# A change to a kernel

A Trainium2 kernel in raw Bass. Each change is traced through the code before it is run; then its result is given, and at the end why.

## The inputs

From the reference program:

~~~python
kernel_name = 'mk_gnn_preln_d2_gnn_r8_53c5c5'
~~~

The reference program's inputs, by name, type and shape:

~~~text
x: float32 [12500, 64]
src: int32 [412500]
dst: int32 [412500]
edge_type_65: int32 [412500]
L1_gnn_W: float32 [2, 65, 64, 64]
L1_gnn_root: float32 [2, 64, 64]
L1_gnn_bias: float32 [2, 64]
L1_gnn_res_W: float32 [2, 64, 64]
L1_gnn_res_b: float32 [2, 64]
~~~

## The kernel

This version passes the check below. Parts that the changes do not touch are left out, as marked.

~~~python
import concourse.bass as bass
from concourse import mybir
from collections import namedtuple
from contextlib import ExitStack
P = 128
W = P // 2
Turn = namedtuple("Turn", "s m n u v y s_half n_half h_half loads gathers then")
class Chain:
    def __init__(self, eng, sem):
        self.eng, self.sem, self.n, self.base = eng, sem, 0, 0
    def __call__(self, ins, wait_alone=None):
        self.n += 1
# ... lines 13 to 18 left out
        self.before, self.per = self.n, per
        self.base, self.n = i * per + self.before, 0
    def leave(self, rounds):
        assert self.n == self.per, (self.n, self.per)
# ... lines 23 to 27 left out
def gnn_kernel(nc, N, E, R, D, x, src, dst, etype, rel_W, root, bias, res_W, res_b,
# ... lines 29 to 32 left out
    S = NB
# ... lines 34 to 36 left out
    NBK = TAILS[-1] + 1
# ... lines 38 to 40 left out
    K = T // J
# ... lines 42 to 45 left out
    CH = -(-(ET + 2 * T) // P)
    ETP = CH * P
    RUN = P + 1
    RX = R + 2
    YW = RX * D
    BANK = 512
    YC = -(-YW // BANK)
# ... lines 53 to 56 left out
    KS = K - 3
    BODY = (1, 0, 1, 1, 1, 1, 0, 1, 1, 1)
    BG, BH = sum(BODY), len(BODY)
    BODIES = (NBK - 5) // (BG + BH)
    LEAVE = NBK - 3 - BODIES * (BG + BH)
    LAST = LEAVE // 2 - (1 - LEAVE // 2 % 2)
    Q = 1 + BODIES * BG + LAST
    NH = NBK - 1 - Q
    ALONE = NH - 1 - BODIES * BH - LAST
    ND = P // 2
    CC = 8
# ... lines 68 to 76 stand in the diff
    assert T == J * K and S % 2 == 0 and NBK * P * RX < 1 << 24
    assert FC * NBK <= BANK and N + OFF < FAR_SRC and Q % 2 == 0 and ALONE in range(4)
    HP_WORDS = NBK * 3 * D // 2
    XTRA = max(2 * GB * P, HP_WORDS + Q * T - 3 * ETP)
    HP0 = 3 * ETP + XTRA - HP_WORDS
    CELLS = (FULL + (1 if REST else 0) + 1) * P
    ctx = ExitStack()
    with ctx:
        def sb(name, shape, dt):
            return ctx.enter_context(nc.sbuf_tensor(name, shape, dt))
# ... lines 87 to 92 left out
                   for l in range(2)]
        key_row = nc.dram_tensor("key_row", [1 + ETP, P], f32, kind="Internal").ap()
        dump = nc.dram_tensor("dump", [P, 2, 16], f32, kind="Internal").ap()
        y_rows = [t.rearrange("(n r) d -> n (r d)", r=RX) for t in y_table]
        x_sb = sb("x_sb", [P, NBK, D], f32)
        edges = sb("edges", [P, 3 * ETP + XTRA], i32)
        src_i = edges[:, 0:ETP]
        extra = edges[:, ETP:ETP + XTRA]
# ... lines 101 to 107 stand in the diff
        onehot = sb("onehot", [P, J, K, W], f32)
        w_raw = sb("w_raw", [P, YW], f32)
        ystage = sb("ystage", [P, 2, SG * BANK], f32)
        w_parts = sb("w_parts", [P, 3, YW], bf16)
        agg_t = sb("agg_t", [P, 2, 2 * P], f32)
        brow = sb("brow", [1, 3 * D], f32)
        ones = sb("ones", [1, P], f32)
        idx_st = sb("idx_st", [P, 2 * J, K], i32)
# ... lines 116 to 141 left out
        nrm = sb("nrm", [P, 4, NE], f32)
# ... lines 143 to 145 left out
        over = sb("over", [P, NH], bf16)
        def flat(t):
            return t[:, :, :].rearrange("p a b -> p (a b)") if len(t.shape) == 3 \
                else t[:, :, :, :].rearrange("p a b c -> p (a b c)")
        w_scr = flat(w_parts).bitcast(f32)
        parts_of = [w_parts[:, :, :],
                    scr[:, 0:3 * YW // 2].bitcast(bf16).rearrange("p (a n) -> p a n", a=3)]
        raw = {"src": w_scr[:, 0:ETP].bitcast(i32), "type": w_sb[:, :].bitcast(i32),
               "dst": scr[:, 0:ETP].bitcast(i32),
               "next": pair_i[:, :], "run": key_col[:, :].bitcast(i32)}
        f_src, f_pair = w_scr[:, 0:ETP], w_sb[:, :]
        f_rel, f_key = scr[:, ETP:2 * ETP], w_raw[:, 0:ETP]
        in_win = flat(rows)[:, 0:ETP // 2].bitcast(bf16)
        ordered = flat(onehot)[:, 0:ETP // 2].bitcast(bf16)
        run_short = flat(ystage)[:, 0:ETP // 2].bitcast(bf16)
        src_lo = key_col[:, 0:ET].bitcast(bf16).rearrange("p (t b) -> p t b", b=2)
        src_hi = pair_i[:, 0:ET].bitcast(bf16).rearrange("p (t b) -> p t b", b=2)
        src_bits = w_raw[:, 0:ETP].bitcast(i32)
        lo_half = w_scr[:, ETP:ETP + ET // K * SIGNS]
        signs_sb = flat(rows)[:, ETP // 2:ETP // 2 + NBK]
        diff = flat(rows)[:, ETP // 2 + P:ETP // 2 + 2 * P]
        hist_oh = flat(ystage).bitcast(bf16)[:, 0:4 * K * P].rearrange("p (a k n) -> p a k n", a=2, k=K)
# ... lines 168 to 173 left out
        same = w_raw[:, KR * P:].bitcast(bf16)[:, 0:KS * 3 * P].rearrange("p (k n) -> p k n", k=KS)
        if ETP >= 2 * KR * P:
# ... lines 176 to 178 left out
        key_b.append(w_raw[:, 0:KR * P])
        HT0 = max(ETP + ET // K * SIGNS, 2 * QB * D)
# ... lines 181 to 183 left out
        def t_buf(n):
            t_at[0] += n
            assert t_at[0] <= 3 * YW // 2
# ... lines 187 to 191 left out
        head_cnt, head_sum = t_buf(NBK), t_buf(P)
        tau = t_buf(NBK).bitcast(i32)
        below_f, start_i = t_buf(GB), t_buf(GB * GROUPS).bitcast(i32)
        node_i, tau_base = upper[:, 0:NBK].bitcast(i32), t_buf(NBK)
        rows_at = extra[:, 0:2 * GB * P].rearrange("p (v k e) -> p v k e", v=2, k=GB)
        head_oh_lo = flat(ystage)[:, 0:CH * P // 2].bitcast(bf16).rearrange("p (c n) -> p c n", c=CH)
        head_oh_hi = flat(ystage)[:, CH * P // 2:CH * (P + NE) // 2].bitcast(bf16)\
            .rearrange("p (c n) -> p c n", c=CH)
# ... lines 200 to 211 stand in the diff
        slot_i, slot_lo, slot_hi = (small[:, k * D:(k + 1) * D].bitcast(i32) for k in (6, 7, 8))
        node_lo = flat(rr)[:, 0:2 * D].bitcast(bf16).rearrange("p (v c b) -> p v c b", v=2, b=2)
        node_hi = flat(rr)[:, 2 * D:4 * D].bitcast(bf16).rearrange("p (v c b) -> p v c b", v=2, b=2)
        RC, OC = J * K * (D + 1), J * K * W
        odd_home = (w_raw[:, :], w_scr, w_scr)
        assert RC + OC <= YW
        def rows_of(l, u):
            if u == 0 or ROOM[l] == J:
# ... lines 220 to 228 left out
        def g_buf(n):
            g_at[0] += n
            return flat(onehot)[:, g_at[0] - n:g_at[0]]
# ... lines 232 to 240 left out
        cells_of = {name: nc.dram_tensor(f"{name}_cells", [CELLS], i32, kind="Internal").ap()
                    for name in ("src", "dst")}
        slot_table = nc.dram_tensor("slot_table", [GROUPS * GB * P, 2 * D], i32, kind="Internal").ap()
        col_table = nc.dram_tensor("col_table", [2, P, ETP], i32, kind="Internal").ap()
# ... lines 245 to 250 left out
        deg_ps = pb("deg_ps")
        hist_ps = [(y_ps[0], y_ps[1]), (signs_ps, deg_ps)]
# ... lines 253 to 277 left out
        g_idx_ready = sem("g_idx_ready")
        g_turned = sem("g_turned")
        g_eq_ready = sem("g_eq_ready")
        g_gathered = [sem(f"g_gathered{k}") for k in range(4)]
        g_rows_ready = sem("g_rows_ready")
        g_summed = sem("g_summed")
        g_new_ready = sem("g_new_ready")
        block_loaded = [sem(f"block_loaded{l}") for l in range(3)]
# ... lines 286 to 292 stand in the diff
        tr_done = sem("tr_done")
        tr_read = sem("tr_read")
        src_read = sem("src_read")
        f_ready = {k: sem(f"{k}_f") for k in ("src", "rel", "key", "pair")}
        key_saved = sem("key_saved")
        hist_ready = sem("hist_ready")
        hist_done = sem("hist_done")
        signs_ready = sem("signs_ready")
# ... lines 301 to 314 left out
        w_ready = [sem(f"w_ready{l}") for l in range(2)]
# ... lines 316 to 337 left out
        HEAD = P - OFF % P
# ... lines 339 to 342 left out
        assert XF + 2 + (XR > 0) == NBK and YG == 3
        def y_cols(c):
            return min(BANK, YW - c * BANK)
        def group_cols(g):
            return min(SG * BANK, YW - g * SG * BANK)
        Y_AFTER = ((), (0, 1), range(2, YG))
        def turns_from(i, s, m, kinds, then):
            out = []
            for k, gathers in enumerate(kinds):
                n = s + m
                out.append(Turn(s=i * BG + s, m=i * BH + m, n=i * (BG + BH) + n, u=s % 2, v=m % 2, y=n % 2,
                                s_half=i * (BG // 2) + s // 2, n_half=i * ((BG + BH) // 2) + n // 2,
                                h_half=i * ((BG + BH) // 2) + (n - 1) // 2, loads=i * (BH // 2) + (m + 1) // 2 + 1,
                                gathers=gathers, then=kinds[k + 1] if k + 1 < len(kinds) else then))
                s, m = s + gathers, m + 1
            return out
        def body_turns(i):
            return turns_from(i, 1, 1, BODY, BODY[0])
        FIRST = turns_from(0, 0, 0, (1,), BODY[0] if BODIES else 1)[0]
        LEAVING = turns_from(0, 1 + BODIES * BG, 1 + BODIES * BH, (1,) + (0,) * ALONE + (1,) * (LAST - 1), 0)
        def spread_root_at(n):
            return 2 * n + 2
# ... lines 365 to 368 left out
        def _(sp):
            def load_weights(l):
                wv = w_raw[:, :].rearrange("d (r k) -> d r k", k=D)
                for half in (0, D):
                    sp.dma_start(wv[half:half + D, 0:R, :], rel_W[l].rearrange("r d k -> d r k"))\
                      .then_inc(w_loaded[l], 16)
                    sp.dma_start(wv[half:half + D, R, :], root[l]).then_inc(w_loaded[l], 16)
                    sp.dma_start(wv[half:half + D, R + 1, :], res_W[l]).then_inc(w_loaded[l], 16)
# ... lines 377 to 393 left out
            for to, of in ((iota_f, iota_row), (pcol, part_col), (tbase, tile_base), (ident, ident_in),
                           (diff, step_diff)):
                sp.dma_start(to if to is diff else to[:, :], of).then_inc(loaded["consts"], 16)
# ... lines 397 to 405 left out
            for name, of in (("src", src), ("dst", dst)):
                to = cells_of[name]
                sp.dma_start(to[0:FULL * P].rearrange("(p c) -> p c", p=P),
                             of[0:FULL * P].rearrange("(p c) -> p c", p=P)).then_inc(cells_saved, 16)
                if REST:
                    sp.dma_start(to[FULL * P:E].rearrange("(p c) -> p c", p=1),
                                 of[FULL * P:E].rearrange("(p c) -> p c", p=1)).then_inc(cells_saved, 16)
                sp.wait_ge(far_filled, 1)
                sp.dma_start(to[E:CELLS].rearrange("(p c) -> p c", p=1), rows_at[0:1, 0, :, :]
# ... lines 415 to 417 left out
            sp.dma_start(key_row[1:1 + ETP, :].rearrange("(c p) e -> p c e", p=P),
                         f_key.rearrange("p (c e) -> p c e", e=P)).then_inc(key_saved, 16)
            sp.dma_start(key_row[0:1, :], f_key[P - 1:P, ETP - P:ETP]).then_inc(key_saved, 16)
            def save_slots(g):
                n = min(GB, NH - g * GB)
                sp.wait_ge(slots_landed[g % 2], 32 * (sum(min(GB, NH - k * GB) for k in range(g % 2, g + 1, 2))))
# ... lines 424 to 431 left out
            def load_keys(m, j):
                of = key_row[m * K:m * K + KR, :] if isinstance(m, int) else key_row[bass.ds(m * K, KR), :]
# ... lines 434 to 438 left out
            def load_rr(l, s, par):
                sp.dma_start(rr[:, par, :], y_rows[l - 1][bass.ds(s * P, P), R * D:YW])\
                  .then_inc(rr_loaded[l][par], 16)
            def save_y(l, s, u, parts=range(YG), at=None):
                at = s if at is None else at
                for g in parts:
                    slot = (YG * u + g) % 2
                    wait_alone(sp, y_read[l], s * YC + min(g * SG + SG, YC) + 1)
                    sp.dma_start(y_rows[l][bass.ds(at * P, P), g * SG * BANK:g * SG * BANK + group_cols(g)],
# ... lines 448 to 454 left out
            with sp.If(in_windows == 1):
                sp.wait_ge(tr_done, 3 * TG)
                sp.wait_ge(key_saved, 32)
                load_weights(0)
                sp.wait_ge(tr_read, 4 * TG)
                for a, of in enumerate((key_col.bitcast(i32), pair_i)):
                    sp.dma_start(col_table[a], of).then_inc(cols_saved, 16)
                for slot in range(2):
                    sp.dma_start(dump[:, slot, :], ystage[:, slot, 0:16]).then_inc(y_saved[0][slot], 16)
                for v in range(2):
# ... lines 465 to 472 stand in the diff
                        load_slots(now.m + 2, now.v)
                    if now is not FIRST:
                        save_y(0, now.n - 1, 1 - now.y, at=now.m + Q)
                    if now.gathers:
                        save_y(0, now.n, now.y, at=now.s)
                sp_turn(FIRST)
                if BODIES:
                    with sp.Fori(0, BODIES) as i:
# ... lines 481 to 486 stand in the diff
                    sp.dma_start(to, col_table[a]).then_inc(cols_back, 16)
                for j in range(J - 1):
                    load_keys(j, j)
                save_y(0, NH + Q - 1, (NH + Q - 1) % 2, at=NH + Q)
                save_y(0, NH + Q, (NH + Q) % 2, at=Q)
                for l in (1, 2):
                    if l < 2:
                        for slot in range(2):
                            sp.dma_start(dump[:, slot, :], ystage[:, slot, 0:16]).then_inc(y_saved[l][slot], 16)
                    if l >= 1:
# ... lines 497 to 499 left out
                        sp.dma_start(rr[:, 0, :], y_rows[l - 1][0:P, R * D:YW]).then_inc(rr_loaded[l][0], 16)
                    if l == 1:
                        sp.wait_ge(w_ready[1], 1)
# ... lines 503 to 526 left out
            with sp.Else():
                sp.wait_ge(key_saved, 32)
                load_weights(0)
# ... lines 530 to 537 left out
                for kind in range(4):
                    def load_edges(t, rows_n):
                        for a, of in enumerate((src, dst, etype)):
                            col_of = of[bass.ds(t * P, rows_n)] if not isinstance(t, int) else \
# ... lines 542 to 557 left out
                    if l >= 1:
                        sp.dma_start(rr[:, 0, :], y_rows[l - 1][0:P, R * D:YW]).then_inc(rr_loaded[l][0], 16)
                    sp.wait_ge(tile_through, kind * (TILES + 1) + TILES + 1)
                    def load_block(s):
                        wait_alone(sp, block_read[l], s + 1)
                        sp.dma_start(g_block, sums_table[kind][bass.ds(s * P, P), :] if not isinstance(s, int)
# ... lines 564 to 580 left out
                    if l < 2:
                        all_y_saved(l)
                        if l == 0:
                            load_weights(1)
                            load_biases(1)
            for b0, b1, finished in ((2, S - 2, S - 1), (S - 2, XF + 2, NBK + 1)):
                sp.wait_ge(h_ready[2], finished)
                at = HEAD + (b0 - 2) * P
                sp.dma_start(out[at:at + (b1 - b0) * P, :].rearrange("(b p) d -> p b d", p=P), x_sb[:, b0:b1, :])\
# ... lines 590 to 595 left out
        def _(pool):
            c0 = FULL // P * P
            for name, value in (("src", NBK * P - OFF), ("dst", -1), ("type", -1), ("next", 1 << 20),
                                ("run", 1 << 20)):
                pool.memset(raw[name][:, (c0 - P if name == "run" else c0):ETP], value).then_inc(fill, 1)
# ... lines 601 to 607 left out
            pool.memset(flat(ystage), 0.0).then_inc(fill, 1)
            pool.memset(ones_col[:, :], 1.0).then_inc(fill, 1)
            pool.memset(flat(agg_t), 0.0).then_inc(fill, 1)
# ... lines 611 to 618 left out
            def nodes_of(g):
                return node_f[:, Q + 1 + g * GB:min(Q + 1 + g * GB + GB, NBK)]
            def members(g):
                return min(GB, NH - g * GB)
            def landed_of(g):
                return sum(members(k) for k in range(g % 2, g + 1, 2))
            def gather_heads(g):
                for k in range(members(g)):
                    b = Q + 1 + g * GB + k
# ... lines 628 to 631 left out
            def find_starts(g):
                n = members(g)
                pool.wait_ge(row_landed[g % 2], 16 * landed_of(g))
                at = rows_at[:, g % 2, 0:n, :]
                at_f = at.bitcast(f32)
                todo(pool.tensor_copy(at_f, at))
# ... lines 638 to 643 left out
                first = tau_base[:, Q + 1 + g * GB:Q + 1 + g * GB + n]
                todo(pool.tensor_tensor(first, first, at_f[:, :, 0:1].rearrange("p k e -> p (k e)"), ALU.add))
                todo(pool.tensor_copy(start_i[:, g * GB:g * GB + n], first))
# ... lines 647 to 675 left out
            pool.memset(flat(rows), 1.0).then_inc(rows_centred, 1)
# ... lines 677 to 679 left out
            with pool.If(in_windows == 1):
                for l in range(3):
# ... lines 682 to 697 left out
                    with pool.Fori(0, S // 2 - 1 if l else Q // 2) as i:
# ... lines 699 to 706 left out
            with pool.Else():
                for kind in range(4):
                    sums, top = (pair_table, NB * P * R - 1) if kind == 0 else (sums_table[kind], NBK * P - 1)
                    def gather(to, table, idx, top=None):
                        more = {} if top is None else {"bounds_check": top, "oob_is_err": False}
                        pool.indirect_dma_start(out=to, out_offset=None, in_=table,
                                                in_offset=bass.IndirectOffsetOnAxis(ap=idx, axis=0), **more)\
                            .then_inc(g_gathered[kind], 16)
                    def add_tile(t):
# ... lines 716 to 721 left out
                        wait_alone(pool, g_new_ready, kind * TILES + t + 1)
# ... lines 723 to 742 left out
        def _(act):
# ... lines 744 to 746 left out
            def turn(a, to):
                for g in range(TG):
# ... lines 749 to 751 left out
                    nc.scalar.activation(to[:, c0:c1], y_ps[n % 2][:, 0:c1 - c0], ACT.Copy)\
# ... lines 753 to 757 left out
            nc.scalar.activation(head_cnt, sums_ps[0][:, 0:NBK], ACT.Copy).then_inc(heads_copied, 1)
            act.wait_ge(heads_summed, 2)
            nc.scalar.activation(head_sum[0:NBK, :], sums_ps[1][0:NBK, 0:P], ACT.Copy).then_inc(heads_copied, 1)
            act.wait_ge(heads_summed, 3)
            nc.scalar.activation(tau, sums_ps[0][:, 0:NBK], ACT.Copy).then_inc(tau_ready, 1)
            nc.scalar.activation(tau_base, sums_ps[0][:, 0:NBK], ACT.Copy, scale=float(P)).then_inc(tau_ready, 1)
# ... lines 764 to 779 left out
            root_of(1, nrm[:, 0, 0:NBK], nrm[:, 0, 0:NBK], bias=eps[:, :])
            root_of(2, nrm[:, 1, 0:NBK], nrm[:, 1, 0:NBK])
            def stage(l, s, u, j):
                q0 = s * T + j * K
                idx = pair_i if l else src_i
                of = idx[:, q0:q0 + K] if isinstance(s, int) else idx[:, bass.ds(q0, K)]
                nc.scalar.activation(idx_of(l, u, j), of, ACT.Copy).then_inc(idx_staged[l], 1)
            def read_sums(l, s, par):
                act.wait_ge(agg_done[l], s * J + ROOM[l])
                act.wait_ge(block_done[l], s + 1)
                nc.scalar.activation(agg_t[0:D + 1, par, :], sums_ps[par][0:D + 1, 0:2 * P], ACT.Copy)\
                  .then_inc(sums_read[l], 1)
            def copy_hT(l, s, v=0):
                act.wait_ge(hT_done[l], s + 1 + 1)
                nc.scalar.activation(hT[:, v, :, :].rearrange("p a n -> p (a n)"), t_ps[:, 0:2 * P], ACT.Copy)\
                  .then_inc(hT_ready[l], 1)
            def emit_y(l, s, u, i, parts=range(YG), copied=False):
                for g in parts:
# ... lines 798 to 801 left out
                    for c in range(g * SG, min(g * SG + SG, YC)):
                        act.wait_ge(y_done[l], s * YC + c + 1)
                        o = (c - g * SG) * BANK
                        nc.scalar.activation(ystage[:, n % 2, o:o + y_cols(c)],
                                             y_ps[c % 2][:, 0:y_cols(c)], ACT.Copy).then_inc(y_read[l], 1)
            act.wait_ge(flag_ready, 1)
            in_windows = act.value_load(flag[0:1, 0:1], min_val=0, max_val=1)
            with act.If(in_windows == 1):
# ... lines 810 to 818 stand in the diff
                    root_of(n, col[:, 2:3], mv[:, 1:2], bias=eps[:, :])
                act.wait_ge(agg_done[0], J)
                for j in range(J):
                    stage(0, 0, 0, j)
                nc.scalar.activation(tick[:, 0:1], eps[:, :], ACT.Copy).then_inc(sums_read[0], 1)
                nc.scalar.activation(col[:, 3:4], eps[:, :], ACT.Copy).then_inc(y_read[0], 1)
                turn(2, key_col)
                turn(3, pair_i)
                def cast_rows():
                    for a in range(3):
                        for n, (b0, b1) in enumerate(block_parts):
                            if a:
                                act.wait_ge(rest_ready, PARTS + (a - 1) * PARTS + n + 1)
                            elif HP0 + b1 * 3 * D // 2 > ETP + XTRA:
                                act.wait_ge(cols_saved, 32)
                            nc.scalar.activation(h_cols[:, b0:b1, a * D:(a + 1) * D], xc[:, b0:b1, :], ACT.Copy)\
                              .then_inc(part_ready, 1)
                def act_turn(now):
                    root = spread_root_at(now.n)
                    if now.gathers:
                        read_sums(0, now.s, 1 - now.u)
                        if not isinstance(now.s, int) or now.s + 1 < Q:
                            for j in range(J):
                                stage(0, now.s + 1, 1 - now.u, j)
                    if now is FIRST:
# ... lines 844 to 856 stand in the diff
                    deg_root(root + (3 if now.gathers else 1))
                    if now is not FIRST:
                        emit_y(0, now.n - 1, 1 - now.y, now.h_half, copied=True)
                    if now.gathers:
                        emit_y(0, now.n, now.y, now.n_half, copied=True)
                act_turn(FIRST)
                if BODIES:
                    with act.Fori(0, BODIES) as i:
# ... lines 865 to 868 left out
                n, root = Q + NH, spread_root_at(Q + NH)
                read_sums(0, Q, 1)
                spread_root(root)
                deg_root(root + 1)
                copy_hT(0, n - 1, (n - 1) % 2)
                spread_root(root + 2)
# ... lines 875 to 877 left out
                for l in (1, 2):
# ... lines 879 to 883 left out
                    nc.scalar.activation(tick[:, l:l + 1], eps[:, :], ACT.Copy).then_inc(sums_read[l], 1)
                    if l < 2:
                        nc.scalar.activation(col[:, 3:4], eps[:, :], ACT.Copy).then_inc(y_read[l], 1)
                    def act_step(i, u, last=False):
                        s = i * 2 + u
                        more = not isinstance(s, int) or s + ahead < S
# ... lines 890 to 911 left out
            with act.Else():
                for l in range(2):
                    nc.scalar.activation(col[:, 3:4], eps[:, :], ACT.Copy).then_inc(y_read[l], 1)
# ... lines 915 to 925 left out
        def _(pe):
# ... lines 927 to 977 left out
            nc.tensor.matmul(block_ps[0:1, 0:NH], ones_col[:, :], over[:, :], start=True, stop=True)\
# ... lines 979 to 1007 left out
            def turn_block(l, s, par, first=True):
                width = D + 1 if l == 0 else D
                pe.wait_ge(sums_read[l], s + 2 if first else s + 1)
                pe.wait_ge(block_read[l], s + 1)
                halves = ([(1 - par, 0)] if first else []) + [(par, P)]
# ... lines 1013 to 1018 left out
            with pe.If(in_windows == 1):
# ... lines 1020 to 1025 left out
                def add_tiles(s, u, j, half, k0, k1):
                    if k0 == 0:
# ... lines 1028 to 1031 left out
                        pe.wait_ge(gathered[0][u][j], half * (16 * K) + 16 * K)
# ... lines 1033 to 1035 left out
                                               onehot_of(0, u)[:, j, k, :], start=False, stop=False)
                    if k1 == K:
                        if j == J - 1:
                            ins = clear_sums(u, D + 1, start=False, stop=True)
                        ins.then_inc(agg_done[0], 1)
                def turn_slots(m):
                    wait_alone(pe, slots_used, m + 1)
                    for half in (0, D):
# ... lines 1044 to 1063 stand in the diff
                    for b in range(b0, b1):
                        ins = nc.tensor.matmul(block_ps[:, 0:3 * D],
                                               counts.rearrange("p (n h) -> p h n", h=NBK)[:, b, :], h_cols[:, b, :],
                                               start=b == 0, stop=b == NBK - 1)
                    if b1 == NBK:
# ... lines 1069 to 1081 stand in the diff
                                    pe.wait_ge(applied_read, m + 1)
                            apply_part(m, NBK * at // parts, NBK * (at + 1) // parts)
                            at += 1
                            if tiles_of and at == parts // 2:
                                add_tiles(*tiles_of)
                THIRDS = [(0, 4), (4, 8), (8, K)] if K > 8 else [(0, 1), (1, 2), (2, K)]
                def pe_turn(now):
                    s, m, n, gathers = now.s, now.m, now.n, now.gathers
                    more, first = not isinstance(m, int) or m + 1 < NH, now is FIRST
                    if first:
                        for j in range(J - 1):
                            add_tiles(s, now.u, j, now.s_half, 0, K)
                        pe.wait_ge(part_ready, 4 * PARTS)
                    else:
                        pe.wait_ge(y_read[0], n * YC - YC + 1)
                    count_chunk(m, 0)
                    pe.wait_ge(applied_read, m + 1)
                    if gathers:
# ... lines 1100 to 1106 stand in the diff
                            if not first:
                                pe.wait_ge(hT_ready[0], n)
                            turn_h(0, n)
                        if gathers and k <= 6 and not first:
                            add_tiles(s, now.u, (k - 1) // 3, now.s_half, *THIRDS[(k - 1) % 3])
                    if gathers:
                        pe.wait_ge(block_read[0], s + 2)
                    if more:
                        turn_slots(m + 1)
                    ys = ([] if first else [(n - 1, 1 - now.y)]) + ([(n, now.y)] if gathers else [])
                    apply_with_y(m, ys, more, (s, now.u, J - 1, now.s_half, 0, K) if gathers else None)
                turn_slots(0)
                pe.wait_ge(tr_read, 4 * TG)
                pe_turn(FIRST)
# ... lines 1121 to 1126 left out
                n = Q + NH
                pe.wait_ge(y_read[0], n * YC - YC + 1)
                pe.wait_ge(applied_read, NH + 1)
                turn_block(0, Q, 0)
# ... lines 1131 to 1136 left out
                for l in (1, 2):
# ... lines 1138 to 1140 left out
                    if l < 2:
                        nc.tensor.transpose(t_ps[:, 0:P], ident_b[:, :], ident_b[:, :]).then_inc(hT_done[l], 1)
                        pe.wait_ge(w_ready[l], 1)
# ... lines 1144 to 1182 left out
            with pe.Else():
                for kind in range(4):
                    cols = D + 1 if kind else 1
                    def add_tile(t):
                        pe.wait_ge(g_idx_ready, kind * TILES + t + 1)
# ... lines 1188 to 1190 left out
                        pe.wait_ge(g_rows_ready, kind * TILES + t + 1)
# ... lines 1192 to 1198 left out
                    if l in (0, 1):
                        pe.wait_ge(w_ready[l], 1)
# ... lines 1201 to 1208 left out
        def _(dve):
# ... lines 1210 to 1240 left out
            for to, of, n in ((head_oh_lo, head_lo, ND), (head_oh_hi, head_hi, NE // 2)):
                ins = V.tensor_tensor(
                    to.rearrange("p c (n b) -> p c n b", b=2),
# ... lines 1244 to 1259 left out
            step(V.tensor_reduce(nrm[:, 2, 0:NBK], x_sb[:, :, :], AX.X, ALU.add))
            step(V.tensor_scalar(nrm[:, 2, 0:NBK], nrm[:, 2, 0:NBK], 1.0 / D, None, ALU.mult))
            for b0, b1 in block_parts:
                V.tensor_tensor(xc[:, b0:b1, :], x_sb[:, b0:b1, :],
                                nrm[:, 2, b0:b1].unsqueeze(2).to_broadcast([P, b1 - b0, D]), ALU.subtract)\
                 .then_inc(xc_ready, 1)
            for n, (b0, b1) in enumerate(block_parts):
                dve.wait_ge(sq_ready, n + 1)
                V.tensor_reduce(nrm[:, 0, b0:b1], sq[:, n % 2, 0:b1 - b0, :], AX.X, ALU.add).then_inc(sq_read, 1)
            dve.wait_ge(sq_read, len(block_parts))
            V.tensor_scalar(nrm[:, 0, 0:NBK], nrm[:, 0, 0:NBK], 1.0 / D, None, ALU.mult).then_inc(sq_in, 1)
# ... lines 1271 to 1288 left out
            V.tensor_scalar_max(nrm[:, 1, 0:NBK], deg_ps[:, 0:NBK], 1.0).then_inc(sq_in, 1)
            dve.wait_ge(sq_out, 2)
            step(V.tensor_tensor(nrm[:, 2, 0:NBK], nrm[:, 0, 0:NBK], nrm[:, 1, 0:NBK], ALU.mult))
            step(V.reciprocal(nrm[:, 3, 0:NBK], nrm[:, 2, 0:NBK]))
            for b0, b1 in block_parts:
                V.scalar_tensor_tensor(xc[:, b0:b1, :], xc[:, b0:b1, :], 0.0,
                                       nrm[:, 3, b0:b1].unsqueeze(2).to_broadcast([P, b1 - b0, D]),
                                       ALU.max, ALU.mult).then_inc(h0_ready, 1)
            dve.wait_ge(over_summed, 1)
            step(V.tensor_reduce(col[0:1, 0:1], block_ps[0:1, 0:NH], AX.X, ALU.add))
# ... lines 1299 to 1306 left out
            def make_onehot(l, q, j):
                dve.wait_ge(agg_done[l], q + 1)
                for k in range(K):
                    at = slice(j * K + k, j * K + k + 1)
                    to = onehot_of(l, s_par[0])[:, j, k, :]
                    if l == 0:
                        ins = V.tensor_scalar(to, iota[:, 0:W], step_rel[:, s_par[0], at], None, ALU.is_equal)
                    else:
                        ins = V.tensor_scalar(to, iota[:, 0:W], step_rel[:, s_par[0], at], step_val[:, s_par[0], at], ALU.is_equal, ALU.mult)
                ins.then_inc(onehot_ready[l], 1)
            def weigh(q, j, s):
                dve.wait_ge(key_loaded[j], s * 16 + 16)
                for k in range(K):
                    at = same[:, k, :] if k < KS else same_more[:, k - KS, :]
                    ins = V.tensor_scalar(at, key_b[j][:, k * P:(k + 3) * P],
# ... lines 1322 to 1336 left out
            def split_w(l):
                dve.wait_ge(w_loaded[l], 16 * 6)
                to = parts_of[l]
                step(V.tensor_copy(to[:, 0, :], w_raw[:, :]))
                step(V.tensor_tensor(w_raw[:, :], w_raw[:, :], to[:, 0, :], ALU.subtract))
                step(V.tensor_copy(to[:, 1, :], w_raw[:, :]))
                step(V.tensor_tensor(to[0:D, 2, :], w_raw[0:D, :], to[0:D, 1, :], ALU.subtract))
                V.tensor_copy(to[D:P, 2, :], to[D:P, 0, :]).then_inc(w_ready[l], 1)
                dve.wait_ge(w_ready[l], 1)
            def finish_block0(s):
                at = s if isinstance(s, int) else None
                xs = x_sb[:, at, :] if at is not None else x_sb[:, bass.ds(s, 1), :].rearrange("p a d -> p (a d)")
# ... lines 1349 to 1362 left out
            def finish_block(l, s, stored=False):
                at = s if isinstance(s, int) else None
                par = s % 2 if at is not None else s_par[0]
# ... lines 1366 to 1371 left out
                dve.wait_ge(rr_loaded[l][par], ((s - par) // 2 if at is not None else s_half[0]) * 16 + 16)
# ... lines 1373 to 1378 left out
                else:
                    xs = x_sb[:, at, :] if at is not None else \
# ... lines 1381 to 1389 left out
            def x_of(at):
                return x_sb[:, at, :] if isinstance(at, int) else x_sb[:, bass.ds(at, 1), :].rearrange("p a d -> p (a d)")
            def ask_deg_root(deg_ap):
                V.tensor_scalar_max(col[:, 0:1], deg_ap, 1.0).then_inc(sq_in, 1)
            def add_to_x(at, root):
                xs = x_of(at)
                dve.wait_ge(sq_out, root)
                step(V.reciprocal(col[:, 1:2], col[:, 1:2]))
                step(V.scalar_tensor_tensor(xs, agg[:, :], col[:, 1:2], xs, ALU.mult, ALU.add), wait_alone)
                step(V.bn_stats(stats[:, :], xs), wait_alone)
                V.bn_aggr(mv[:, :], stats[:, :]).then_inc(sq_in, 1)
            def norm_x(n, at, root):
                dve.wait_ge(sq_out, root)
                step(V.reciprocal(col[:, 2:3], col[:, 2:3]))
                step(V.tensor_scalar(h[:, :], x_of(at), mv[:, 0:1], col[:, 2:3], ALU.subtract, ALU.mult))
                split_h(0, n)
# ... lines 1406 to 1410 left out
            def take_counted(m):
                dve.wait_ge(applied, m + 1)
                V.tensor_reduce(agg[:, :], block_ps[:, 0:3 * D].rearrange("p (a d) -> p d a", a=3), AX.X, ALU.add)\
                 .then_inc(applied_read, 1)
                dve.wait_ge(applied_read, m + 2)
            def match_slots(m, v, loads):
                dve.wait_ge(slots_loaded[v], loads * 16)
                at = m + Q + 1
                step(V.tensor_copy(node_now[:, :], node_f[:, bass.ds(at, 1)]))
                step(V.tensor_scalar(slot_miss, slots_in[:, v, 0, :], node_now[:, :], None, ALU.is_equal, ALU.add,
                                     accum_out=edge_cnt[:, v:v + 1]))
                step(V.tensor_scalar(slot_miss, slot_miss, -float(FAR_SRC), float(FAR_SRC + OFF), ALU.mult, ALU.add))
                V.tensor_tensor(slot_src, slot_miss, slots_in[:, v, 1, :], ALU.add).then_inc(slots_used, 1)
            def split_slots(m, v):
                dve.wait_ge(slots_turned, m + 1)
                V.tensor_copy(slot_i, block_ps[:, 0:D]).then_inc(slots_read, 1)
                dve.wait_ge(slots_read, m + 1)
                step(V.tensor_single_scalar(slot_lo, slot_i, P - 1, ALU.bitwise_and))
                step(V.tensor_single_scalar(slot_hi, slot_i, 7, ALU.arith_shift_right))
# ... lines 1430 to 1445 stand in the diff
            in_windows = dve.value_load(flag[0:1, 0:1], min_val=0, max_val=1)
            with dve.If(in_windows == 1):
                for v in range(2):
                    dve.wait_ge(slots_saved[v], (GROUPS + 1 - v) // 2 * 16)
                V.tensor_copy(col[:, 0:1], eps[:, :]).then_inc(h_ready[0], 1)
                V.tensor_copy(tick[:, 3:4], eps[:, :]).then_inc(block_read[0], 1)
                V.tensor_copy(stats[:, 0:1], eps[:, :]).then_inc(applied_read, 1)
                dve.wait_ge(tr_done, 4 * TG)
                def ahead(m, s, v, u, loads, gathers):
                    match_slots(m, v, loads)
                    split_slots(m, v)
                    if gathers:
# ... lines 1458 to 1491 stand in the diff
                ahead(0, 0, 0, 0, 1, True)
                split_rows()
                split_w(0)
                dve_turn(FIRST)
                if BODIES:
                    with dve.Fori(0, BODIES) as i:
                        step.enter(i, BG * 17 + (BH - BG) * 8 + BH * 7)
                        for now in body_turns(i):
                            dve_turn(now)
# ... lines 1501 to 1507 stand in the diff
                norm_x(Q + NH, Q, spread_root_at(Q + NH) + 2)
                split_w(1)
                dve.wait_ge(cols_back, 32)
                for l in (1, 2):
                    V.tensor_copy(col[:, 0:1], eps[:, :]).then_inc(h_ready[l], 1)
                    V.tensor_copy(tick[:, 3 + l:4 + l], eps[:, :]).then_inc(block_read[l], 1)
                    with dve.Fori(0, S // 2) as i:
                        s_half[0] = i
# ... lines 1516 to 1534 left out
            with dve.Else():
# ... lines 1536 to 1544 left out
                for kind in range(4):
# ... lines 1546 to 1548 left out
                    def add_tile(t):
# ... lines 1550 to 1562 left out
                        V.tensor_copy(g_target_b, g_target.to_broadcast([P, P])).then_inc(g_idx_ready, 1)
# ... lines 1564 to 1574 left out
                        V.tensor_copy(g_rank, eps[:, :]).then_inc(g_rows_ready, 1)
                        dve.wait_ge(g_summed, kind * TILES + t + 1)
                        cols = D + 1 if kind else 1
                        V.tensor_tensor(g_new[:, 0:cols], g_old[:, 0:cols], sums_ps[1][:, 0:cols], ALU.add)\
                         .then_inc(g_new_ready, 1)
# ... lines 1580 to 1627 left out
    N, D = inputs["x"].shape
# ... lines 1629 to 1637 left out
~~~

## The check

Each version is built for the chip and then run in the instruction-level simulator with its race detector on. The run must end, and the outputs must be finite and agree with the reference within bounds. A version can fail by a data race, a semaphore race, a deadlock, NaN or inf, wrong values, a read of memory that it has not written, or a refusal by the build. The simulator fills memory that was never written with NaN and refuses most reads of bytes that still belong to an earlier tile.

## Change 1, to the kernel above

~~~diff
--- before.py
+++ after.py
@@ -68,9 +68,11 @@
     CHUNKS = ND // CC
     FILLS = 2 * CHUNKS
     FC = CC // 2
-    RING = 4
+    NEAR = 4
     NE = NBK + NBK % 2
-    EVICTS = 2 * FILLS
+    BY_DVE = ((1, 1),)
+    DVE_EVICTS = len(BY_DVE) * CHUNKS
+    ACT_EVICTS = 2 * FILLS - DVE_EVICTS
     GB = 4
     GROUPS = -(-NH // GB)
     FAR_SRC = 1 << 14
@@ -101,7 +103,7 @@
         pair_i = edges[:, ETP + XTRA:2 * ETP + XTRA]
         key_col = edges[:, 2 * ETP + XTRA:3 * ETP + XTRA].bitcast(f32)
         dst_rel = sb("dst_rel", [P, ETP], f32)
-        w_room = sb("w_room", [P, max(ETP, RING * CC * P // 2 + (RING - 1) * CC * NE // 2)], f32)
+        w_room = sb("w_room", [P, max(ETP, NEAR * CC * P // 2 + (NEAR - 1) * CC * NE // 2)], f32)
         w_sb = w_room[:, 0:ETP]
         scr = sb("scr", [P, max(2 * ETP, NBK * (D + 1), NBK * P // 2, 3 * YW // 2)], f32)
         rows = sb("rows", [P, J, K, D + 1], f32)
@@ -200,12 +202,19 @@
         assert CH * (P + NE) // 2 <= 2 * SG * BANK
         h_cols = edges[:, HP0:HP0 + HP_WORDS].bitcast(bf16).rearrange("p (h c) -> p h c", c=3 * D)
         counts = scr[:, 0:NBK * P // 2].bitcast(bf16)
-        lo_oh = [w_room[:, r * CC * P // 2:(r + 1) * CC * P // 2].bitcast(bf16)
-                 .rearrange("p (k n) -> p k n", k=CC) for r in range(RING)]
-        hi_at = RING * CC * P // 2
-        hi_oh = [(w_room[:, hi_at + r * CC * NE // 2:hi_at + (r + 1) * CC * NE // 2] if r < RING - 1 else
-                  nrm[:, :, :].rearrange("p a b -> p (a b)")).bitcast(bf16)
-                 .rearrange("p (k n) -> p k n", k=CC) for r in range(RING)]
+        LO_WORDS, HI_WORDS = CC * P // 2, CC * NE // 2
+        far_at = (CHUNKS - NEAR) * LO_WORDS
+        lo_rooms = [w_room[:, r * LO_WORDS:(r + 1) * LO_WORDS] for r in range(NEAR)] + \
+                   [w_raw[:, r * LO_WORDS:(r + 1) * LO_WORDS] for r in range(CHUNKS - NEAR)]
+        hi_rooms = [w_room[:, NEAR * LO_WORDS + r * HI_WORDS:NEAR * LO_WORDS + (r + 1) * HI_WORDS]
+                    for r in range(NEAR - 1)] + [flat(nrm)] + \
+                   [w_raw[:, far_at + r * HI_WORDS:far_at + (r + 1) * HI_WORDS] for r in range(CHUNKS - NEAR)]
+        assert (CHUNKS - NEAR) * (LO_WORDS + HI_WORDS) <= YW and 4 * NE == HI_WORDS
+        lo_oh = [room.bitcast(bf16).rearrange("p (k n) -> p k n", k=CC) for room in lo_rooms]
+        hi_oh = [room.bitcast(bf16).rearrange("p (k n) -> p k n", k=CC) for room in hi_rooms]
+        def counts_at(half, f):
+            at = half * ND + f * FC
+            return counts[:, at * NBK:(at + FC) * NBK]
         small = flat(same_more).bitcast(f32)
         slots_in = small[:, 0:4 * D].bitcast(i32).rearrange("p (v a d) -> p v a d", v=2, a=2)
         slot_miss, slot_src = small[:, 4 * D:5 * D], small[:, 5 * D:6 * D]
@@ -286,7 +295,7 @@
         slots_loaded, slots_used = edges_loaded[0:2], padded
         slots_turned, slots_read = g_turned, g_idx_ready
         hist_oh_ready, hist_put = g_eq_ready, g_summed
-        hist_by_act = g_rows_ready
+        hist_by_act, hist_by_dve = g_rows_ready, g_idx_ready
         applied, applied_read = tile_through, sums_zeroed
         cols_back = sums_saved[0]
         ident_ready = sem("ident_ready")
@@ -465,8 +474,6 @@
                     sp.wait_ge(slots_saved[v], (GROUPS + 1 - v) // 2 * 16)
                 for m in range(2):
                     load_slots(m, m)
-                sp.wait_ge(w_ready[0], 1)
-                load_weights(1)
                 def sp_turn(now):
                     if not isinstance(now.m, int) or now.m + 2 < NH:
                         wait_alone(sp, slots_used, now.m + 1)
@@ -481,6 +488,9 @@
                         for now in body_turns(i):
                             sp_turn(now)
                 for now in LEAVING:
+                    if now.m == NH - 1:
+                        sp.wait_ge(hist_put, NH * FILLS)
+                        load_weights(1)
                     sp_turn(now)
                 sp.wait_ge(applied, NH)
                 for a, to in enumerate((key_col.bitcast(i32), pair_i)):
@@ -810,9 +820,9 @@
                 def read_back(m, f):
                     act.wait_ge(hist_put, m * FILLS + f + 1)
                     for half in range(2):
-                        nc.scalar.activation(
-                            counts[:, (half * ND + f * FC) * NBK:(half * ND + f * FC + FC) * NBK],
-                            hist_ps[f % 2][half][:, 0:FC * NBK], ACT.Copy).then_inc(hist_by_act, 1)
+                        if (f % 2, half) not in BY_DVE:
+                            nc.scalar.activation(counts_at(half, f), hist_ps[f % 2][half][:, 0:FC * NBK], ACT.Copy)\
+                              .then_inc(hist_by_act, 1)
                 def deg_root(n):
                     root_of(n, col[:, 1:2], col[:, 0:1])
                 def spread_root(n):
@@ -844,13 +854,13 @@
                         cast_rows()
                     for f in range(FILLS):
                         read_back(now.m, f)
-                        if f == 1 and now is not FIRST:
+                        if f == 3 and now is not FIRST:
                             spread_root(root)
-                        if f == 3 and now.gathers:
+                        if f == 5 and now.gathers:
                             deg_root(root + 1)
-                        if f == 5 and now is not FIRST:
+                        if f == 9 and now is not FIRST:
                             copy_hT(0, now.n - 1, 1 - now.y)
-                        if f == 7 and now.gathers:
+                        if f == 9 and now.gathers:
                             spread_root(root + 2)
                         if f == 13 and now.gathers:
                             copy_hT(0, now.n, now.y)
@@ -1044,20 +1054,21 @@
                         ins = nc.tensor.matmul(block_ps[half:half + D, 0:D], slot_src[half:half + D, :],
                                                ident[half:half + D, half:half + D], start=True, stop=True)
                     ins.then_inc(slots_turned, 1)
+                def act_evicts(f):
+                    return (f + 1) * 2 - (f + 1) // 2 * len(BY_DVE)
                 def count_chunk(m, k):
                     pe.wait_ge(hist_oh_ready, m * CHUNKS + k + 1)
                     for e in range(2):
                         f = 2 * k + e
-                        n = m * FILLS + f
-                        if isinstance(n, int) and n < 2:
-                            pass
-                        elif f >= 2:
-                            pe.wait_ge(hist_by_act, m * EVICTS + 2 * (f - 1))
+                        if k:
+                            pe.wait_ge(hist_by_act, m * ACT_EVICTS + act_evicts(f - 2))
+                            if e:
+                                pe.wait_ge(hist_by_dve, m * DVE_EVICTS + k * len(BY_DVE))
                         for c in range(FC):
                             for half in range(2):
                                 ins = nc.tensor.matmul(hist_ps[e][half][:, c * NBK:(c + 1) * NBK],
-                                                       lo_oh[k % RING][half * D:half * D + D, e * FC + c, :],
-                                                       hi_oh[k % RING][half * D:half * D + D, e * FC + c, 0:NBK],
+                                                       lo_oh[k][half * D:half * D + D, e * FC + c, :],
+                                                       hi_oh[k][half * D:half * D + D, e * FC + c, 0:NBK],
                                                        start=True, stop=True)
                         ins.then_inc(hist_put, 1)
                 def apply_part(m, b0, b1):
@@ -1069,13 +1080,14 @@
                         ins.then_inc(applied, 1)
                 def apply_with_y(m, ys, more, tiles_of=None):
                     parts, at = len(ys) * YC, 0
-                    pe.wait_ge(hist_by_act, m * EVICTS + EVICTS - 2)
+                    pe.wait_ge(hist_by_act, m * ACT_EVICTS + act_evicts(FILLS - 2))
                     for n, v in ys:
                         pe.wait_ge(hT_ready[0], n + 1)
                         for c in range(YC):
                             transform_chunk(0, n, c, v)
                             if at == 0:
-                                pe.wait_ge(hist_by_act, m * EVICTS + EVICTS)
+                                pe.wait_ge(hist_by_act, m * ACT_EVICTS + ACT_EVICTS)
+                                pe.wait_ge(hist_by_dve, m * DVE_EVICTS + DVE_EVICTS)
                                 if more:
                                     pe.wait_ge(slots_read, m + 2)
                                 else:
@@ -1100,7 +1112,7 @@
                         turn_block(0, s, now.u)
                     for k in range(1, CHUNKS):
                         count_chunk(m, k)
-                        if k == 3 and not first:
+                        if k == 4 and not first:
                             pe.wait_ge(hT_ready[0], n - 1)
                             turn_h(0, n - 1)
                         if k == 6 and gathers:
@@ -1430,16 +1442,19 @@
                 step(V.tensor_copy(node_lo[:, v, :, :], slot_lo.unsqueeze(2).to_broadcast([P, D, 2])))
                 step(V.tensor_copy(node_hi[:, v, :, :], slot_hi.unsqueeze(2).to_broadcast([P, D, 2])))
             def chunk_onehots(m, v, k):
-                if k >= RING:
-                    dve.wait_ge(hist_put, m * FILLS + 2 * (k - RING) + 2)
-                elif not isinstance(m, int) or m:
-                    dve.wait_ge(hist_put, m * FILLS - FILLS + 2 * (k + CHUNKS - RING) + 2)
+                if not isinstance(m, int) or m:
+                    dve.wait_ge(hist_put, m * FILLS - FILLS + 2 * k + 2)
                 for to, of, n in ((lo_oh, node_lo, ND), (hi_oh, node_hi, NE // 2)):
                     ins = V.tensor_tensor(
-                        to[k % RING].rearrange("p k (n b) -> p k n b", b=2),
+                        to[k].rearrange("p k (n b) -> p k n b", b=2),
                         iota[:, 0:2 * n].rearrange("p (n b) -> p n b", b=2).unsqueeze(1).to_broadcast([P, CC, n, 2]),
                         of[:, v, k * CC:(k + 1) * CC, :].unsqueeze(2).to_broadcast([P, CC, n, 2]), ALU.is_equal)
                 ins.then_inc(hist_oh_ready, 1)
+            def evict(m, k):
+                dve.wait_ge(hist_put, m * FILLS + 2 * k + 2)
+                for e, half in BY_DVE:
+                    V.tensor_copy(counts_at(half, 2 * k + e), hist_ps[e][half][:, 0:FC * NBK])\
+                     .then_inc(hist_by_dve, 1)
             s_par, s_half = [0], [None]
             n_before = step.n
             dve.wait_ge(flag_ready, 1)
@@ -1458,34 +1473,42 @@
                         s_par[0] = u
                         take_step(0, s, u)
                         make_onehot(0, s * J, 0)
-                    for k in range(RING):
+                    for k in range(NEAR):
                         chunk_onehots(m, v, k)
                     if gathers:
                         make_onehot(0, s * J + 1, 1)
                         make_onehot(0, s * J + 2, 2)
-                def finish_counted(now, chunk):
-                    take_counted(now.m - 1)
-                    add_to_x(now.m + Q, spread_root_at(now.n) - 1)
-                    if chunk:
-                        chunk_onehots(now.m, now.v, RING)
-                    norm_x(now.n - 1, now.m + Q, spread_root_at(now.n))
+                    if not isinstance(m, int) or m:
+                        far_onehots(m, v)
+                def far_onehots(m, v):
+                    for k in range(NEAR, CHUNKS):
+                        chunk_onehots(m, v, k)
                 def dve_turn(now):
-                    s, m, v, root = now.s, now.m, now.v, spread_root_at(now.n)
+                    s, m, v, n, gathers = now.s, now.m, now.v, now.n, now.gathers
+                    root = spread_root_at(n)
                     if now is FIRST:
-                        chunk_onehots(m, v, RING)
+                        far_onehots(m, v)
+                        evict(m, 0)
+                        evict(m, 1)
                     else:
-                        finish_counted(now, True)
-                    if now.gathers:
+                        take_counted(m - 1)
+                        evict(m, 0)
+                        add_to_x(m + Q, root - 1)
+                        evict(m, 1)
+                    if gathers:
                         take_gathered(s)
                         ask_deg_root(edge_cnt[:, 2:3])
-                    chunk_onehots(m, v, RING + 1)
-                    if now.gathers:
+                    evict(m, 2)
+                    if now is not FIRST:
+                        norm_x(n - 1, m + Q, root)
+                    evict(m, 3)
+                    if gathers:
                         add_to_x(s, root + 1)
-                    chunk_onehots(m, v, RING + 2)
-                    if now.gathers:
-                        norm_x(now.n, s, root + 2)
-                    for k in range(RING + 3, CHUNKS):
-                        chunk_onehots(m, v, k)
+                    evict(m, 4)
+                    if gathers:
+                        norm_x(n, s, root + 2)
+                    for k in range(5, CHUNKS):
+                        evict(m, k)
                     ask_deg_root(edge_cnt[:, v:v + 1])
                     if not isinstance(m, int) or m + 1 < NH:
                         ahead(m + 1, s + now.gathers, 1 - v, (now.u + now.gathers) % 2, now.loads, now.then)
@@ -1501,7 +1524,9 @@
                         step.leave(BODIES)
                 for now in LEAVING:
                     dve_turn(now)
-                finish_counted(turns_from(0, Q, NH, (1,), 0)[0], False)
+                take_counted(NH - 1)
+                add_to_x(NH + Q, spread_root_at(Q + NH) - 1)
+                norm_x(Q + NH - 1, NH + Q, spread_root_at(Q + NH))
                 take_gathered(Q)
                 ask_deg_root(edge_cnt[:, 2:3])
                 add_to_x(Q, spread_root_at(Q + NH) + 1)
~~~

### Trace

1. The diff in order.
- Constants: RING=4 becomes NEAR=4. BY_DVE=((1,1),), DVE_EVICTS and ACT_EVICTS replace EVICTS.
- `w_room`: same size under the new name.
- One-hot rooms: eight lo/hi rooms. Chunks 0-3 sit in `w_room` and `nrm`, chunks 4-7 in `w_raw`. `counts_at` names the count slices.
- Semaphores: `hist_by_dve = g_idx_ready` is added.
- SP: `load_weights(1)` moves to the turn m=NH-1, behind `hist_put`.
- ACT: `read_back` skips (e=1, half=1), and the root and hT positions move.
- PE: `count_chunk` and `apply_with_y` get new waits, and `turn_h` of n-1 moves to k=4.
- DVE: `chunk_onehots` gets new waits. `evict`, `far_onehots` and a new order in `dve_turn` are added. The tail writes out `finish_counted`.

2. Constants. ND=64 and CC=8 give CHUNKS=8, FILLS=16 and FC=4. DVE_EVICTS=8 and ACT_EVICTS=32-8=24. `act_evicts(0)`=2, `act_evicts(1)`=4-1=3, `act_evicts(2)`=6-1=5, `act_evicts(14)`=30-7=23, `act_evicts(15)`=32-8=24. ACT posts two increments for an even fill and one for an odd fill, so the running totals 2, 3, 5, ..., 23, 24 agree.

3. Rooms. Each lo room is 8*128/2=512 words, and a hi room is 8*NE/2=4*NE, which equals `nrm`'s 4*NE. Four far rooms of each kind are asserted to fit in YW. The bf16 view of fp32 words gives CC*P and CC*NE elements, which suits both rearranges.

4. Does `w_raw` still hold weights 0 when far one-hots are written? The order is `ahead(0,...)`, `split_rows()`, `split_w(0)`, `dve_turn(FIRST)`. For m=0, `ahead` skips `far_onehots` through `if not isinstance(m, int) or m`. `split_w` ends with `dve.wait_ge(w_ready[l], 1)`, after the last read of `w_raw`. This closes.

5. Does the moved `load_weights(1)` overwrite far rooms in use? SP waits for `hist_put` NH*FILLS, the last count matmul, and every one-hot write precedes the matmul that uses it. Can SP hang there? The PE counts of m=NH-1 need ACT and DVE evictions and `y_read` from the turn before, whose saves SP has already issued. `emit_y` of this turn comes after ACT's fills, and nothing in the counts needs this turn's `save_y`. Whether `rows_of(0, 1)` can lie in `w_raw` depends on ROOM, which is left out.

6. One-hot reuse. For m>=1, chunk k waits for `m*16 - 16 + 2k + 2`, both fills of the same chunk one turn before. For m=1, k=0 that is 2, and for k=7 it is 16. `node_lo[:, v]` alternates by turn. For m=0 the near rooms hold no earlier one-hots: `w_room` last held `f_pair`, whose reads `dve.wait_ge(tr_done, 4 * TG)` covers, and `nrm` was last read in preparation code, which later `step` waits on DVE cover. This holds.

7. Order of ACT and DVE in a middle turn. DVE runs take_counted, evict 0, add_to_x(root-1), evict 1, take_gathered, ask, evict 2, norm_x(root), evict 3, add_to_x(root+1), evict 4, norm_x(root+2). ACT runs spread_root after fill 3, deg_root after fill 5, and copy_hT then spread_root after fill 9. Fill 3 needs chunk 1, which needs at most evict 0. Fill 5 needs evict 1, and fill 9 needs evict 3, which follows `norm_x(root)`, met by the spread root after fill 3. PE issues `turn_h` for n-1 after chunk 4, before chunk 5, so `copy_hT` after fill 9 is served. No cycle appears.

8. Step counts. The helpers with `step` calls run as often as before, so `BG * 17 + (BH - BG) * 8 + BH * 7` is unchanged. `evict` uses no step.

9. Does the new semaphore count only evictions? The alias lines say `slots_turned, slots_read = g_turned, g_idx_ready` and `hist_by_act, hist_by_dve = g_rows_ready, g_idx_ready`. So `slots_read` and `hist_by_dve` are one semaphore. In the windows branch, `split_slots` posts on it: `V.tensor_copy(slot_i, block_ps[:, 0:D]).then_inc(slots_read, 1)`. `evict` posts on it eight times per turn. The waits of both users count their own increments only.

10. First turn, with values. `ahead(0, ...)` runs `split_slots(0, 0)`, so the semaphore is 1 before any eviction. It then posts `hist_oh_ready` 1 to 4 for chunks 0-3. DVE still has onehots, split_rows, split_w and far_onehots before `evict(0, 0)`. PE in `count_chunk(0, 1)`:
- It waits for `hist_oh_ready` >= 2, met.
- At e=0 it waits for `hist_by_act` >= 2, from ACT's fill 0.
- At e=1 it waits for `hist_by_act` >= 3. ACT posts that after fill 1 half 0 without any eviction by DVE.
- It then waits for `hist_by_dve` >= 0*8+1 = 1, already met by the slot copy.

PE then writes `hist_ps[1][1]` (`deg_ps`) for fill 3, while `evict(0, 0)` is to read fill 1 from that bank.

11. Does another edge order them? `evict(0, 0)` waits only for `hist_put` >= 2, which orders the read after fill 1 and not before fill 3. Between chunks 0 and 1, PE passes `applied_read` >= 1, from the initial tick, and `turn_block(0, 0, ...)`, which waits for `sums_read`, posted by ACT, and for `block_read` >= 1, the initial tick. `take_gathered` comes later on DVE, and `block_read` >= s+2 is waited for only after all the chunks. No printed edge runs from the eviction to fill 3. The Trainium skill's PSUM page says VectorE reading a bank that TensorE writes at the same time is a collision, and that such pairs need a semaphore guard per bank and quadrant.

12. Later turns. At m=1 the true total before evictions is 1+8+1=10, while PE waits for 8+k, so chunks 1 and 2 pass at once. `split_slots(1, ...)` waits for >= 2, already met by turn 0's evictions, so `slot_i` is read with no wait on its copy. The Trainium skill's VectorE page says back-to-back dependence on one engine is not safe without one. PE's `slots_read` >= m+2 is likewise met early.

13. Is it instead a semaphore race? Every increment comes from DVE, whose queue is strict FIFO by the skill, so each value names one instruction; the value names the wrong one. The surplus only releases `wait_ge` early, so it cannot hang. Fill 1's lost counts would also give wrong values, but the unordered accesses are met first.

14. Weighing: sizes, ACT totals and root order hold. The shared `g_idx_ready` leaves PE's fill 3 and DVE's eviction of fill 1 unordered in `deg_ps` in the very first turn, on every schedule. The forecast is a data race on a PSUM bank, ahead of the wrong values it would produce.

Verdict before the run: it fails with a data race (chance of passing: 4 in 100).

### Result

The version failed with a data race.

~~~text
PsumBankConflict: PSUM bank conflict (core 0): DVE READ(deg_ps) and the earlier PE WRITE(deg_ps) both use PSUM bank 7, partitions 0-31, and nothing orders them: the earlier instruction is PE instruction #3460 and engine DVE is only synchronized with PE instructions through #3442.
Prior Instruction I-7745 :  PE Matmult out=[dt.float32@deg_ps_set+297:[[512, 128], [1, 99]]] in=[dt.bfloat16@w_room_set+431580:[[6656, 64], [1, 99]], dt.bfloat16@w_room_set+427904:[[6656, 64], [1, 128]]] start_tensor_calc=True stop_tensor_calc=True tile_size=(64, 128) tile_position=(64, 0)  update:S[g_summed]++1
Current Instruction I-15529 : DVE TensorCopy wait:S[g_summed]>=2 out=[dt.bfloat16@scr_set+6732:[[13312, 128], [1, 396]]] in=[dt.float32@deg_ps_set:[[512, 128], [1, 396]]]  update:S[g_idx_ready]++1
~~~

## Trying a fix

Step 9 found the alias and step 10 its effect. The update `S[g_idx_ready]++1` on the DVE copy is `hist_by_dve`, also `slots_read`. Instruction I-15529 is `evict(0, 0)`, waiting on `g_summed` >= 2; PE's I-7745 is the unordered `deg_ps` write. Evictions need their own DVE counter: `g_new_ready` appears in print only in the other branch.

~~~diff
--- before.py
+++ after.py
@@ -296,5 +296,5 @@
         slots_turned, slots_read = g_turned, g_idx_ready
         hist_oh_ready, hist_put = g_eq_ready, g_summed
-        hist_by_act, hist_by_dve = g_rows_ready, g_idx_ready
+        hist_by_act, hist_by_dve = g_rows_ready, g_new_ready
         applied, applied_read = tile_through, sums_zeroed
         cols_back = sums_saved[0]
~~~

PE's wait for m*8+k now counts evictions alone, so fill 2k+1 follows `evict(k - 1)`, and `slots_read` again counts only slot copies. The final total per turn is 8, matching DVE_EVICTS. No semaphore is added. The remaining risks are a left-out use of `g_new_ready` before or inside the windows branch, and a second fault in the moved `load_weights(1)` or the new DVE order. Both look unlikely from the printed waits. Chance of passing: 85 in 100.

The patched version passed the check.

The run confirms that an eviction count of its own satisfies the simulator and its race detector; the patched version was not run on a chip. The patch cures the fault and gives up no part of the change. "`g_new_ready` appears in print only in the other branch" overlooks its declaration, `g_new_ready = sem("g_new_ready")`, ahead of both branches; its printed waits and increments are in Else.

## Why change 1 failed

The deciding rule is from the code: a counted wait proves its event only if no other increment can stand in for one that it means to count. An increment that the wait does not count is harmless when it is ordered after the wait, or after the increments that the wait counts; the slot copy of the first turn comes before both.

Before the change ACT made every eviction and posted it on `hist_by_act`, while `g_idx_ready` counted only slot copies in the windows branch. Each count therefore stood for one kind of event.

A chip could be harmed too: the Trainium skill's PSUM page gives a collision error for overlapping TensorE writes and VectorE reads in one bank and quadrant, and fill 1 could be overwritten before it is copied.

The trace in hindsight. Steps 9 to 11 decided it, and they hold: the shared name, the value 1 from the slot copy, and fill 3 against the eviction of fill 1. The second fault that step 12 names, `slots_read` met early, is absent from the patched version, where that semaphore again counts only slot copies. Step 5 left the place of `rows_of` open because its lines are not printed. The pass of the patched version shows that the moved weight load, the far rooms and the new ACT and DVE order meet this check, but settles nothing about the chip.

To carry over. When a change adds a counted semaphore as an alias of an existing one, list every increment that reaches the same object before or inside that branch, and test for each wait of either user whether the others' increments can meet it before its own event.
